# A change to a kernel

A Trainium2 kernel in raw Bass. Each change is traced through the code before it is run; then its result is given, and at the end why.

## The inputs

From the reference program:

~~~python
kernel_name = 'mk_hybrid_d2_jaxref_r8_fc8d51'
~~~

The reference program's inputs, by name, type and shape:

~~~text
L0_attn_a_x: float32 [1, 2048, 128]
L0_attn_a_W_DQ: float32 [128, 32]
L0_attn_a_W_UQ: float32 [32, 128]
L0_attn_a_W_QR: float32 [32, 64]
L0_attn_a_W_DKV: float32 [128, 32]
L0_attn_a_W_UK: float32 [32, 128]
L0_attn_a_W_UV: float32 [32, 128]
L0_attn_a_W_KR: float32 [128, 4]
L0_attn_a_W_O: float32 [128, 128]
L0_attn_b_W_write: float32 [128, 128]
L0_attn_b_W_read: float32 [128, 128]
L0_attn_b_decay: float32 []
L0_attn_b_log_alpha: float32 []
L0_ffn_index_b: int32 [256]
L0_ffn_index_t: int32 [256]
L0_ffn_sw1: float32 [64, 128]
L0_ffn_sb1: float32 [64]
L0_ffn_sw2: float32 [64, 128]
L0_ffn_sb2: float32 [64]
L0_ffn_sw3: float32 [128, 64]
L0_ffn_sb3: float32 [128]
L0_ffn_s_ln_g: float32 [64]
L0_ffn_s_ln_b: float32 [64]
L0_ffn_sg_w: float32 [1, 128]
L0_ffn_sg_b: float32 [1]
L0_ffn_eg_w: float32 [8, 128]
L0_ffn_eg_b: float32 [8]
L0_ffn_exp_bias: float32 [8]
L0_ffn_ew1: float32 [8, 64, 128]
L0_ffn_eb1: float32 [8, 64]
L0_ffn_ew2: float32 [8, 64, 128]
L0_ffn_eb2: float32 [8, 64]
L0_ffn_ew3: float32 [8, 128, 64]
L0_ffn_eb3: float32 [8, 128]
L0_ffn_sel_ln_g: float32 [64]
L0_ffn_sel_ln_b: float32 [64]
L1_attn_a_Wq: float32 [1024, 128]
L1_attn_a_Wk: float32 [1024, 128]
L1_attn_a_Wv: float32 [1024, 128]
L1_attn_a_Wo: float32 [128, 1024]
L1_attn_a_bo: float32 [128]
L1_attn_b_W_qkv: float32 [384, 128]
L1_attn_b_W_out: float32 [128, 128]
L1_ffn_gate_w: float32 [8, 128]
L1_ffn_gate_bias: float32 [8]
L1_ffn_w1: float32 [8, 256, 128]
L1_ffn_w2: float32 [8, 128, 256]
L1_ffn_w3: float32 [8, 256, 128]
L1_ffn_sw1: float32 [256, 128]
L1_ffn_sw2: float32 [128, 256]
L1_ffn_sw3: float32 [256, 128]
~~~

## The kernel

This version passes the check below. Parts that the changes do not touch are left out, as marked.

~~~python
import itertools
from contextlib import ExitStack
import numpy as np
import concourse.bass as bass
from concourse import mybir
ACT = mybir.ActivationFunctionType
ALU = mybir.AluOpType
F32 = mybir.dt.float32
BF16 = mybir.dt.bfloat16
I32 = mybir.dt.int32
F32R = mybir.dt.float32r
AX = mybir.AxisListType
P = 128
S = 2048
T = S // P
G = 4
NB = 512
SPLIT = 4
XO = 4
EPS = 1e-5
STAGES = 8
NH, DH, DR, DL = 16, 8, 4, 32
DQK = DH + DR
# ... lines 24 to 26 left out
NE, FH, M = 8, 64, 256
CD = 64
NX, GI = 9, 256
PARTS = [(0, 0), (0, 1), (1, 0)]
ROWS = [0, 12, 24]
ROWN = 36
# ... lines 33 to 35 left out
        self.tensor, self.words, self.native, self.at = tensor, words, native, 0
    def reset(self):
        self.at = 0
    def take(self, *shape, dtype=None):
        n = int(np.prod(shape))
        words = n if dtype is not BF16 else n // 2
        view = self.tensor[:, self.at:self.at + words]
        self.at += words
        assert self.at <= self.words, (self.at, self.words)
        if dtype not in (None, self.native):
            view = view.bitcast(dtype)
        if len(shape) > 1:
            names = "abcde"[:len(shape)]
            view = view.rearrange(f"p ({' '.join(names)}) -> p {' '.join(names)}",
                                  **{c: n for c, n in zip(names, shape)})
        return view
def program(nc, I, out):
    ctx = ExitStack()
    with ctx:
        def sb(name, shape, dt=F32):
            return ctx.enter_context(nc.sbuf_tensor(name, shape, dt))
        def sem(name):
            return ctx.enter_context(nc.semaphore(name))
        pair = [ctx.enter_context(nc.psum_tensor(f"pair{i}", [P, 2, NB], F32)) for i in range(4)]
        bank = [pair[i // 2][:, i % 2, :] for i in range(8)]
        x = sb("x", [P, T, P])
        xn = sb("xn", [P, T, P])
        xnT = sb("xnT", [P, XO + S])
        ident = sb("ident", [P, P])
# ... lines 65 to 72 left out
        ROUND = 4 * S + 2 * WEIGHTS
        ARENA = 46500 - ROUND
        LATER_AT = 18804
        arena = Arena(sb("arena", [P, ARENA]), ARENA)
        rounded = Arena(sb("rounded", [P, ROUND], F32R), ROUND, F32R)
        xr = rounded.take(2, S)
# ... lines 79 to 95 left out
        def xtile(t):
            return slice(XO + P * t, XO + P * (t + 1))
# ... lines 98 to 132 left out
        def ln_low_group(pool, k, g):
            if k == 7 and g < G - 1:
                pool.wait_ge(g_whi, 3 + g + 1)
            else:
                pool.wait_ge(ln_xnT, 4 * k + g + 1)
            pool.tensor_tensor(xr[:, 1, NB * g:NB * (g + 1)], xnT[:, xcol(g)],
                               xr[:, 0, NB * g:NB * (g + 1)].bitcast(F32), ALU.subtract).then_inc(ln_lo, 1)
# ... lines 140 to 159 left out
        def ln_group_scalar(act, k, g, home=None, high=True):
# ... lines 161 to 164 left out
            act.activation(xnT[:, xcol(g)], home[:, :], ACT.Copy).then_inc(ln_xnT, 1)
# ... lines 166 to 171 left out
        arena.at = T * NH * 32
# ... lines 173 to 187 left out
        arena.at = fold_words
# ... lines 189 to 193 left out
        arena.at = mla_words
# ... lines 195 to 198 left out
        arena.at = mla_words
# ... lines 200 to 275 left out
        def mla_load(sp):
            sp.wait_ge(m_zeroed, 2)
            for half in range(2):
                cols = slice(S // 2 * half, S // 2 * (half + 1))
                for rows in (slice(0, 32), slice(64, 96)):
                    sp.dma_start(cosT[rows, cols], I["cosT"][rows, cols]).then_inc(a_cos[half], 16)
                    sp.dma_start(sinT[rows, cols], I["sinT"][rows, cols]).then_inc(a_cos[half], 16)
            sp.dma_start(m_wo, I["WO"]).then_inc(a_wo2, 16)
        def mla_sync(sp):
# ... lines 285 to 292 left out
            def back(g):
# ... lines 294 to 297 left out
                for side in range(2):
                    for c in range(3):
                        for i in range(2):
                            rows = 48 * (g % 2) + DQK * i
# ... lines 302 to 313 left out
        def rope_add(pool, rows, half, b):
            cols = slice(NB * b, NB * (b + 1))
            pool.tensor_tensor(z[rows, half, cols], z[rows, half, cols], ropes[rows, b % 2], ALU.add).then_inc(a_z, 1)
        def mla_gpsimd(pool, loop_hook):
# ... lines 318 to 323 left out
            for m, (kind, n, h) in enumerate(RING):
# ... lines 325 to 329 left out
                elif kind == "scores":
# ... lines 331 to 333 left out
                    if masked[n]:
                        pool.wait_ge(a_clip, clip_to[m])
                        pool.affine_select(out=pring[:, r, :, c:c + P], in_=pring[:, r, :, c:c + P],
                                           compare_op=ALU.is_ge, fill=0.0, base=0,
                                           pattern=[[0, 2], [1, P]], channel_multiplier=-1).then_inc(a_mask, 1)
                    if h == 1:
                        loop_hook(n)
        def mla_select_gpsimd(pool):
# ... lines 342 to 345 left out
            pool.affine_select(out=low, in_=low, compare_op=ALU.is_ge, fill=0.0, base=-ROWS[1],
                               pattern=[[-64, 2], [-DQK, 2]], channel_multiplier=1).then_inc(m_zeroed, 1)
            pool.wait_ge(m_zeroed, 4)
            pool.affine_select(out=low, in_=low, compare_op=ALU.is_ge, fill=0.0, base=ROWS[1] + DQK - 1,
                               pattern=[[64, 2], [DQK, 2]], channel_multiplier=-1).then_inc(m_zeroed, 1)
# ... lines 351 to 360 left out
        def mla_fold_scalar(act):
# ... lines 362 to 365 left out
            act.activation(m_wv, bank[2][:, 0:P], ACT.Copy).then_inc(a_folded, 1)
        def mla_scalar(act):
            def value_copy(g):
                act.wait_ge(a_v, g + 1)
                act.activation(vpad[:, 4 * g:4 * g + 4, :, 0:DH],
                               bank[6 + g % 2][:, :].rearrange("p (t h d) -> p t h d", t=4, h=NH),
                               ACT.Copy).then_inc(a_vcopied, 1)
# ... lines 373 to 376 left out
            for m, (kind, n, h) in enumerate(RING):
# ... lines 378 to 383 left out
                if kind == "turned":
                    act.activation(attnT, home[m][:, 0, :], ACT.Copy).then_inc(a_exp, 1)
                elif kind == "xnT":
                    act.activation(xnT[:, xcol(h)], home[m][:, 0, :], ACT.Copy).then_inc(a_exp, 1)
                elif kind == "scores":
# ... lines 389 to 393 left out
                    act.activation(pring[:, r % 6, :, c:NB], home[m][:, :, c:NB], ACT.Exp,
                                   scale=float(1.0 / np.sqrt(np.float32(DQK)))).then_inc(a_exp, 1)
# ... lines 396 to 400 left out
                else:
# ... lines 402 to 404 left out
                    act.activation(parts[0:CP, c % 2, :, 0, :], home[m][0:CP, :, :], ACT.Copy).then_inc(a_exp, 1)
# ... lines 406 to 408 left out
            act.activation(oT[:, 0], bank[7][:, :], ACT.Copy).then_inc(a_atc, 1)
            ffn_centred_scalar(act, 1)
        def mla_vector(dve):
# ... lines 412 to 430 left out
            for b in range(G):
# ... lines 432 to 434 left out
                rope(b, pair[b % 3]).then_inc(a_rope, 1)
# ... lines 436 to 441 left out
            def norm_block(j):
# ... lines 443 to 445 left out
                dve.reciprocal(rdenA[:, :].rearrange("p (i h) -> p i h", i=4), o[:, :, :, DH]).then_inc(a_rden, 1)
# ... lines 447 to 453 left out
            for m, (kind, n, h) in enumerate(RING):
# ... lines 455 to 482 left out
                elif kind == "compact":
                    c = compacts.index((kind, n, h))
                    dve.tensor_tensor(parts[0:CP, c % 2, :, 1, :], home[m][0:CP, :, :],
                                      parts[0:CP, c % 2, :, 0, :].bitcast(F32), ALU.subtract).then_inc(a_clip, 1)
# ... lines 487 to 504 left out
        def mla_fold_tensor(pe):
            pe.wait_ge(a_w, 64)
            pe.matmul(bank[0][:, 0:2 * HR], m_dqT[0:DL, :], m_qr2[0:DL, :]).then_inc(a_fold, 1)
            pe.transpose(bank[1][:, 0:DL], m_dkvT[0:DL, :], ident[0:DL, 0:DL]).then_inc(a_fold, 1)
            pe.matmul(bank[2][:, 0:P], m_dkvT[0:DL, :], m_uv[0:DL, :]).then_inc(a_fold, 1)
        def mla_tensor(pe):
# ... lines 511 to 545 left out
            def twist(m):
                _, _, b = RING[m]
                free(m)
                pe.matmul(home[m][0:64, 0, :], m_wab[:, 2, 0:64], xnT[:, xcol(b)]).then_inc(a_scores, 1)
            def prepare(m):
# ... lines 551 to 556 left out
                for side in range(2):
                    rows = slice(64 * side, 64 * side + 64)
# ... lines 559 to 583 left out
            def scores(n):
# ... lines 585 to 590 left out
                for h in range(2):
                    m = place[("scores", n, h)]
                    free(m)
                    for i in range(2):
                        rows = slice(64 * i, 64 * i + ROWN)
# ... lines 596 to 598 left out
            def values(n):
# ... lines 600 to 607 left out
                for head in range(4):
                    r = 2 * n + head // 2
                    ins = pe.matmul(bank[6 + j % 2][32 * head:32 * head + DH + 1, c:NB], vpad[:, kt, 4 * g + head, :],
                                    pring[:, r % 6, head % 2, c:NB], start=(kt == 0), stop=(n == last_unit[(g, qb)]),
                                    tile_position=(0, 32 * head))
# ... lines 613 to 683 left out
        arena.at = resid_words
        f_i1, f_i2 = arena.take(2, M + 2), arena.take(M + 2)
        arena.at = resid_words
        f_bt = arena.take(2, NE + 1, FH, dtype=BF16)
        arena.at = resid_words
# ... lines 689 to 835 left out
        def ffn_centred_scalar(act, part):
# ... lines 837 to 840 left out
            else:
                act.wait_ge(f_fold, 3)
                act.activation(f_w3[0:FH, 4, :], bank[5][0:FH, 0:P], ACT.Copy).then_inc(f_fold, 1)
# ... lines 844 to 859 left out
        def ffn_scalar(act, rep):
            act.wait_ge(f_gath, rep + 1)
            act.activation(f_xm, bank[4][:, 0:M], ACT.Copy).then_inc(f_xmc, 1)
# ... lines 863 to 880 left out
            for m in range(2):
# ... lines 882 to 887 left out
                act.activation(f_moe[:, m, :], bank[5 + 2 * m][:, P:2 * P], ACT.Copy).then_inc(f_moc, 1)
# ... lines 889 to 891 left out
        def ffn_vector(dve, rep):
# ... lines 893 to 937 left out
            dve.tensor_tensor(sc[:, LOG], bank[5][:, 0:2 * (NE + 1)].rearrange("p (m e) -> p m e", m=2),
                              f_bg.unsqueeze(1).broadcast_to([P, 2, NE + 1]), ALU.add).then_inc(f_lg, 1)
# ... lines 940 to 992 left out
        def ffn_gather(pe, rep, g):
# ... lines 994 to 999 left out
            if rep == 0 and g == 1:
                pe.wait_ge(f_fold, 2)
                pe.matmul(bank[5][0:FH, 0:P], f_mid[0:FH, 0:FH], f_w3[0:FH, 4, :])
                for kt in range(5):
                    rows = P if kt < 4 else FH
# ... lines 1005 to 1011 left out
        def ffn_tensor(pe, rep):
# ... lines 1013 to 1051 left out
            def turn_chosen(m):
# ... lines 1053 to 1055 left out
                pe.transpose(bank[5 + 2 * m][0:FH + NE + 1, 0:P], f_z[:, m, 4 * P:], ident[:, :]).then_inc(f_zturn, 1)
            def chosen_out(m):
                pe.wait_ge(f_zc, 2 * rep + m + 1)
                for kt in range(5):
                    rows = P if kt < 4 else FH + NE + 1
# ... lines 1061 to 1089 left out
        arena.at = later_words
# ... lines 1091 to 1096 left out
        arena.at = keep_words
# ... lines 1098 to 1127 left out
        def dla_gpsimd(pool):
# ... lines 1129 to 1132 left out
            pool.iota(b_expoi[:, 2 * P + 1:2 * P + 2], [[1, 1]], base=P, channel_multiplier=0).then_inc(b_iota, 1)
            pool.wait_ge(b_iota, 3)
            pool.affine_select(out=b_pow[:, 0:P], in_=b_pow[:, 0:P], compare_op=ALU.is_ge, fill=0.0, base=-1,
                               pattern=[[1, P]], channel_multiplier=-1).then_inc(b_iota, 1)
            for g in range(G):
                pool.wait_ge(ln_xnT, 8 + g + 1)
                pool.tensor_tensor(b_xdec[:, 4 * g:4 * g + 4, :], xnT[:, xcol(g)].rearrange("p (t n) -> p t n", t=4),
                                   b_pow[:, P:2 * P].unsqueeze(1).broadcast_to([P, 4, P]), ALU.mult).then_inc(b_xd, 1)
# ... lines 1141 to 1168 left out
        def dla_vector(dve):
# ... lines 1170 to 1181 left out
            for g in range(G):
                dve.wait_ge(b_scm, g + 1)
                dve.tensor_tensor(b_sm2[:, 4 * g:4 * g + 4, :], bank[g][:, :].rearrange("p (t n) -> p t n", t=4),
                                  b_pow[:, 0:P].unsqueeze(1).broadcast_to([P, 4, P]), ALU.mult).then_inc(b_smd, 1)
# ... lines 1186 to 1198 left out
        def dla_tensor(pe):
# ... lines 1200 to 1202 left out
            for g in range(G):
                pe.wait_ge(ln_xnT, 8 + g + 1)
                for i in range(4):
                    ins = pe.matmul(bank[g][:, P * i:P * (i + 1)], xnT[:, xtile(4 * g + i)], b_wv)
# ... lines 1207 to 1209 left out
                for i in range(4):
                    ins = pe.transpose(bank[4 + g % 2][:, P * i:P * (i + 1)], xnT[:, shifted(4 * g + i)], ident[:, :])
                ins.then_inc(b_wt, 1)
            for g in range(G):
                pe.wait_ge(b_vc, g + 1)
                for i in range(4):
                    t = 4 * g + i
                    ins = pe.matmul(bank[g][:, P * i:P * (i + 1)], xnT[:, shifted(t)], xnT[:, xtile(t)])
# ... lines 1218 to 1235 left out
        arena.at = LATER_AT
# ... lines 1237 to 1241 left out
        c_wvT = arena.take(NH, CD)
        c_woT = arena.take(NH // 2, P)
        c_bo = arena.take(P)
        c_wnat_words = arena.at
        c_wnat = arena.take(2, NH // 2, P)
        rounded.at = 4 * S
        g_w = [rounded.take(NX * GI) for _ in range(3)]
        g_wlo = [rounded.take(NX * GI) for _ in range(3)]
        later_load = sem("later_load")
        qk_load = sem("qk_load")
        g_stage = [sem(f"g_stage{i}") for i in range(2)]
        g_split = sem("g_split")
        def later_weights(sp):
            sp.wait_ge(x_ready, 4)
            sp.dma_start(c_wqkT, I["C_wqkT"]).then_inc(qk_load, 16)
            sp.dma_start(d_w, I["D_w"]).then_inc(later_load, 16)
            sp.dma_start(g_gw, I["G_gw"]).then_inc(later_load, 16)
            sp.dma_start(g_gb, I["G_gb"].partition_broadcast(P)).then_inc(later_load, 16)
            sp.dma_start(g_pref, I["F_pref"].partition_broadcast(P)).then_inc(later_load, 16)
            sp.wait_ge(x_ready, 16)
            sp.dma_start(c_wnat, I["C_wnat"]).then_inc(later_load, 16)
            sp.dma_start(c_bo, I["C_bo"].partition_broadcast(P)).then_inc(later_load, 16)
# ... lines 1264 to 1279 stand in the diff
        c_diag = arena.take(2 * NH)
        c_rr = arena.take(2 * NH)
        c_ch = arena.take(NH)
        c_ones = arena.take(P)
        c_mask = arena.take(P)
        c_cnt = arena.take(P)
        c_cnti = arena.take(P, dtype=I32)
# ... lines 1287 to 1298 stand in the diff
        c_kv = arena.take(NH, CD)
        c_vhT = arena.take(NH // 2, P)
        assert arena.at >= ffn_words
        c_wqkT = arena.take(2, NH * CD)
        arena.at -= 2 * NH * CD
        c_s = arena.take(NH, P)
        work_words = arena.at
        arena.at = raw_words
        g_raw = arena.take(2, NX * GI)
        arena.at = work_words
        c_wr = []
# ... lines 1310 to 1315 stand in the diff
        c_consts = sem("c_consts")
        c_qk = sem("c_qk")
        c_sqd = sem("c_sqd")
# ... lines 1319 to 1324 stand in the diff
        c_apc = sem("c_apc")
        c_whi = sem("c_whi")
        c_wlo = sem("c_wlo")
# ... lines 1328 to 1333 left out
        c_vhd = sem("c_vhd")
        c_kvm = sem("c_kvm")
        c_kvd = sem("c_kvd")
# ... lines 1337 to 1373 stand in the diff
                xg = x[:, 4 * g:4 * g + 4, :]
                ins = pool.tensor_tensor(xg, xg, c_bo.unsqueeze(1).broadcast_to([P, 4, P]), ALU.add)
# ... lines 1376 to 1387 stand in the diff
                for i in range(4):
                    hs = slice(4 * i, 4 * i + 4)
                    pool.wait_ge(c_apc, 4 * t + i + 1)
                    if t:
                        pool.wait_ge(c_dm, t)
                    pool.tensor_tensor(c_z[:, hs, :], c_a[:, hs, :],
                                       c_cum[:, P * t:P * (t + 1)].unsqueeze(1).broadcast_to([P, 4, P]), ALU.mult
                                       ).then_inc(c_zd, 1)
                if t and t % 4 == 0:
# ... lines 1397 to 1402 stand in the diff
                act.activation(c_wr[side][:, 0], c_wqkT[:, side], ACT.Copy).then_inc(c_whi, 1)
        def cla_scalar(act):
            ln_group_scalar(act, 4, 0)
            ln_group_scalar(act, 4, 1)
            for n in range(2 * T):
                if n in (2, 4):
                    ln_group_scalar(act, 4, n // 2 + 1)
                act.wait_ge(c_qk, n + 1)
                if n >= 2:
# ... lines 1412 to 1422 stand in the diff
                        act.wait_ge(c_num, 4 * t)
                        act.wait_ge(c_zd, 4 * t)
# ... lines 1425 to 1434 stand in the diff
                act.activation(c_v[:, t % 2].rearrange("p (a h) d -> p a (h d)", a=2), pair[2][:, :, :],
# ... lines 1436 to 1448 stand in the diff
                dve.tensor_tensor(c_wr[side][:, 1], c_wqkT[:, side], c_wr[side][:, 0].bitcast(F32), ALU.subtract
                                  ).then_inc(c_wlo, 1)
        def cla_vector(dve):
            c = lambda ins: link(dve, dve_done, "dve_done", ins)
            for n in range(2 * T):
                dve.wait_ge(c_sqd, n + 1)
                side, t = divmod(n, T)
                dve.tensor_reduce(c_n2[:, t, NH * side:NH * (side + 1)],
                                  c_sq[:, n % 2, :].rearrange("p (h d) -> p h d", d=CD), AX.X, ALU.add
                                  ).then_inc(c_n2d, 1)
            dve.wait_ge(c_n2d, 2 * T)
            dve.tensor_reduce(c_mx, c_n2.rearrange("p t h -> p h t"), AX.X, ALU.max).then_inc(c_norm, 1)
            dve.wait_ge(c_consts, 2)
            dve.tensor_copy(c_cnt, c_cnti)
            dve.wait_ge(c_norm, 2)
            dve.tensor_reduce(c_r[0:2 * NH, 0:1], bank[4][0:2 * NH, 0:P], AX.X, ALU.max).then_inc(c_norm, 1)
            dve.wait_ge(c_norm, 4)
            dve.tensor_scalar(c_diag[0:2 * NH, :], ident[0:2 * NH, 0:2 * NH], c_r[0:2 * NH, 1:2], None, ALU.mult
                              ).then_inc(c_norm, 1)
            dve.wait_ge(c_norm, 6)
            c(dve.tensor_copy(c_rr, bank[4][:, 128:128 + 2 * NH]))
            c(dve.tensor_tensor(c_ch, c_rr[:, 0:NH], c_rr[:, NH:2 * NH], ALU.mult))
            for n, i in enumerate(A_ORDER):
# ... lines 1472 to 1474 left out
                dve.tensor_tensor(hs, bank[i].rearrange("p (h n) -> p h n", h=4),
                                  ch.unsqueeze(2).broadcast_to([P, 4, P]), ALU.mult).then_inc(c_asd, 1)
            dve.wait_ge(ln_xnT, 20)
            def running_sum(g):
                if g:
                    dve.wait_ge(c_cumd, g)
                dve.tensor_tensor_scan(c_cum[:, NB * g:NB * (g + 1)], xnT[:, xcol(g)], c_zero[:, 0:NB],
                                       c_cum[:, NB * g - 1:NB * g] if g else 0.0, ALU.add, ALU.add).then_inc(c_cumd, 1)
# ... lines 1483 to 1492 stand in the diff
                    dve.wait_ge(c_consts, 3)
                dve.wait_ge(c_out, t + 1)
                ins = dve.tensor_tensor(x[:, t, :], bank[7][:, 0:P], x[:, t, :], ALU.add)
                ins.then_inc(x_ready if t % 4 == 3 else c_xadd, 1)
            for t in range(T):
                for i in range(4):
                    hs = slice(4 * i, 4 * i + 4)
# ... lines 1500 to 1502 left out
                    dve.tensor_tensor(c_ar[:, 1, hs, :], bank[i].rearrange("p (h n) -> p h n", h=4),
                                      c_ar[:, 0, hs, :].bitcast(F32), ALU.subtract).then_inc(c_alo, 1)
                if t:
                    outputs(t - 1)
                for i in range(4):
                    hs = slice(4 * i, 4 * i + 4)
                    dve.wait_ge(c_scm, 4 * t + i + 1)
                    dve.scalar_tensor_tensor(c_s[:, hs, :], bank[i].rearrange("p (h n) -> p h n", h=4), 1.0,
                                             c_mask.unsqueeze(1).broadcast_to([P, 4, P]), ALU.add, ALU.mult
# ... lines 1512 to 1514 left out
                else:
                    for g in range(1, G):
                        running_sum(g)
# ... lines 1518 to 1524 stand in the diff
                        ln_moment(dve, 5, g)
                    elif phase == 1:
                        ln_normalise(dve, 5, g)
                    elif phase == 3:
                        gate_steps(dve, 0, g, (0,), bank[5])
                if t in (8, 12):
# ... lines 1531 to 1539 stand in the diff
                        dve.wait_ge(c_kvm, 4 * t + i + 1)
                        own = bank[i][:, 0:4 * CD].rearrange("p (h d) -> p h d", h=4)
                        if t:
# ... lines 1543 to 1550 stand in the diff
            moe_low(dve, 0, 0)
            update(T - 1)
            ln_moment(dve, 5, G - 1)
# ... lines 1554 to 1558 left out
        def cla_tensor(pe):
# ... lines 1560 to 1562 left out
            for n in range(2 * T):
# ... lines 1564 to 1572 left out
                for a in range(2):
                    for q, (v, w) in enumerate(PARTS):
                        ins = pe.matmul(pair[(n + 2) % 3][:, a, :], xr[:, v, P * t:P * (t + 1)],
                                        c_wr[side][:, w, NB * a:NB * (a + 1)], start=(q == 0), stop=(q == 2))
                ins.then_inc(c_qk, 1)
            pe.wait_ge(c_sqd, 2 * T - 2)
            pe.wait_ge(later_load, LATER)
            for n, i in enumerate(A_ORDER):
                if n == 2:
                    pe.wait_ge(c_sqd, 2 * T)
                rows = slice(CD * (i // 2), CD * (i // 2 + 1))
                for j in range(4):
                    ins = pe.matmul(bank[i][:, P * j:P * (j + 1)], c_wnat[rows, 0, 4 * (i % 2) + j, :],
                                    c_wnat[rows, 1, 4 * (i % 2) + j, :])
                ins.then_inc(c_am, 1)
                if n == 2:
                    pe.wait_ge(c_norm, 1)
                    pe.transpose(bank[4][0:2 * NH, 0:P], c_mx, ident[:, :]).then_inc(c_norm, 1)
            pe.wait_ge(c_norm, 5)
            pe.matmul(bank[4][:, 128:128 + 2 * NH], c_ones[0:2 * NH, :], c_diag[0:2 * NH, :]).then_inc(c_norm, 1)
            ends = c_cum.rearrange("p (t n) -> p t n", n=P)[:, 0:T - 1, P - 1]
            def ends_of_chunks():
                pe.wait_ge(c_cumd, G)
                for j in range(NH // 2):
                    ins = pe.matmul(bank[5][:, T * j + 1:T * (j + 1)], c_wvT[:, 2 * j:2 * j + 2, :], ends)
                ins.then_inc(c_norm, 1)
            def project(t):
                for i in range(4):
                    if t == 0:
                        pe.wait_ge(c_asd, (3, 4, 4, 4)[i])
                    elif t < T:
                        pe.wait_ge(c_kvd, 4 * (t - 1) + i + 1)
# ... lines 1605 to 1624 stand in the diff
                    ins = pe.matmul(bank[7][:, 0:P], c_vhT[:, j, :], c_woT[:, j, :], start=(j == 0), stop=(j == NH // 2 - 1))
# ... lines 1626 to 1643 stand in the diff
                pe.wait_ge(c_vc, t + 1)
                if t >= 6 and t % 4 == 2:
                    ln_group_tensor(pe, 5, (t - 6) // 4, bank[5])
# ... lines 1647 to 1650 left out
                for j in range(NH // 2):
# ... lines 1652 to 1656 left out
                    if t:
                        for i in range(2):
                            pe.matmul(o[CD * i:CD * (i + 1), :], c_kv[:, 2 * j + i, :], c_a[:, 2 * j + i, :],
                                      start=True, stop=False, tile_position=(0, CD * i))
                    if j % 2 == 0:
                        pe.wait_ge(c_scd, 4 * t + j // 2 + 1)
                    for i in range(2):
                        ins = pe.matmul(o[CD * i:CD * (i + 1), :], c_v[:, t % 2, 2 * j + i, :], c_s[:, 2 * j + i, :],
# ... lines 1665 to 1685 stand in the diff
        g_wb0 = arena.take(NE, NB)
        g_s = arena.take(3, NB)
        g_yT = arena.take(2, NB)
        assert arena.at <= 8576
        arena.at = 8576
# ... lines 1691 to 1693 left out
        arena.at = c_wnat_words
# ... lines 1695 to 1699 left out
        rounded.at = XR_WORDS
        g_hh = rounded.take(4, 2, NB)
# ... lines 1702 to 1719 left out
        STEPS = [(b, e) for b in range(G) for e in range(NX)]
        HALVES = [(b, e, i) for b, e in STEPS for i in range(2)]
        NHALF = len(HALVES)
        ends = {b: max(m for m, h in enumerate(HALVES) if h[0] == b) for b in range(G)}
        begins = {b: min(m for m, h in enumerate(HALVES) if h[0] == b) for b in range(G)}
# ... lines 1725 to 1729 left out
        def gate_logits(pe, rep, part, home):
            pe.wait_ge(ln_xnT, 20 + 8 * rep + part + 1)
            for i in range(4):
                ins = pe.matmul(home[:, NE * i:NE * (i + 1)], xnT[:, xtile(4 * part + i)], g_gw)
            ins.then_inc(g_gate, 1)
        def gate_turn(pe, rep, part, home):
            pe.wait_ge(g_wtd, 4 * rep + part + 1)
            pe.transpose(home[0:4 * NE, 0:P], g_wt[:, part].rearrange("p e t -> p (e t)"), ident[:, :]).then_inc(g_wtt, 1)
        def gate_exponent(act, rep, part):
            ts = slice(4 * part, 4 * part + 4)
            act.wait_ge(g_gd, 4 * rep + part + 1)
            act.activation(g_lg[:, 2, ts], g_lg[:, 1, ts], ACT.Exp).then_inc(g_ge, 1)
        def gate_turned(act, rep, part, home):
            act.wait_ge(g_wtt, 4 * rep + part + 1)
            act.activation(g_wT[0:4 * NE, part, :], home[0:4 * NE, 0:P], ACT.Copy).then_inc(g_wTd, 1)
        def gate_steps(dve, rep, part, steps, home=None):
            c = lambda ins: link(dve, dve_done, "dve_done", ins)
            ts = slice(4 * part, 4 * part + 4)
# ... lines 1748 to 1757 left out
            if 0 in steps:
# ... lines 1759 to 1761 left out
                dve.tensor_tensor(L[:, 1], lg, over(red[:, 0]), ALU.subtract).then_inc(g_gd, 1)
            if 1 in steps:
                dve.wait_ge(g_ge, 4 * rep + part + 1)
                c(dve.tensor_reduce(red[:, 1], L[:, 2], AX.X, ALU.add))
                c(dve.reciprocal(red[:, 2], red[:, 1]))
# ... lines 1767 to 1777 left out
        def moe_up(pe, rep, m):
# ... lines 1779 to 1783 left out
            for a in range(2):
# ... lines 1785 to 1788 left out
                for q, (w, v) in enumerate(PARTS):
                    source = (g_w, g_wlo)[w][a]
                    ins = pe.matmul(bank[mm % 2] if a == 0 else bank[2 + mm % 4],
                                    source[:, GI * e + P * i:GI * e + P * (i + 1)],
                                    xr[:, v, NB * b:NB * (b + 1)], start=(q == 0), stop=(q == 2))
# ... lines 1794 to 1800 left out
        def moe_high(act, rep, m):
# ... lines 1802 to 1805 left out
            act.activation(g_hh[:, mm % 4, 0, :], bank[2 + mm % 4], ACT.Copy).then_inc(g_hi, 1)
# ... lines 1807 to 1815 left out
        def moe_low(dve, rep, m):
            mm = NHALF * rep + m
            dve.wait_ge(g_hi, mm + 1)
            dve.tensor_tensor(g_hh[:, mm % 4, 1, :], bank[2 + mm % 4], g_hh[:, mm % 4, 0, :].bitcast(F32),
                              ALU.subtract).then_inc(g_lo, 1)
        def moe_sync(sp, rep):
# ... lines 1822 to 1824 left out
            def get(b):
                sp.wait_ge(g_wst, 16 * (4 * rep + b + 1))
                if b >= 2:
                    sp.wait_ge(g_sw, NWEIGHTED * rep + weighted[ends[b - 2]])
                elif rep == 0 and b == 0:
                    sp.wait_ge(c_dm, T)
                elif rep == 0:
                    sp.wait_ge(x_ready, 20)
                else:
                    sp.wait_ge(g_sw, NWEIGHTED)
                for q in range(4):
                    if 4 * rep + b:
                        sp.wait_ge(g_wbl[q], 16 * (4 * rep + b))
                    src = g_wd[rep, b, 8 * q:8 * (q + 1), :].rearrange("r n -> (r n)")
# ... lines 1839 to 1843 left out
        def moe_gpsimd(pool, rep):
            for m, (b, e, i) in enumerate(HALVES):
# ... lines 1846 to 1857 left out
        def moe_scalar(act, rep):
            k = 5 + 2 * rep
            def result(b):
# ... lines 1861 to 1863 left out
                act.activation(g_yT[:, b % 2, :], bank[6 + b % 2], ACT.Copy).then_inc(g_yc, 1)
# ... lines 1865 to 1908 left out
        def moe_tensor(pe, rep):
# ... lines 1910 to 1916 left out
            def down(m):
# ... lines 1918 to 1920 left out
                if m == begins[b]:
                    if b == 0:
                        if rep == 1:
# ... lines 1924 to 1929 stand in the diff
                        pe.wait_ge(x_ready, 4 * k + b - 1)
                for q, (w, v) in enumerate(PARTS):
                    source = (g_w, g_wlo)[w][2]
                    ins = pe.matmul(bank[6 + b % 2], source[:, GI * e + P * i:GI * e + P * (i + 1)], g_hh[:, mm % 4, v, :],
                                    start=(m == begins[b] and q == 0), stop=(m == ends[b] and q == 2))
                ins.then_inc(g_dn, 1)
            def turn(b):
                pe.wait_ge(g_yc, 4 * rep + b + 1)
                for i in range(4):
                    ins = pe.transpose(bank[6 + b % 2][:, P * i:P * (i + 1)], g_yT[:, b % 2, P * i:P * (i + 1)], ident[:, :])
# ... lines 1940 to 1962 left out
        rounded.at = XR_WORDS
        d_aT = rounded.take(2, S)
        d_v = arena.take(T, P)
        d_p = arena.take(2, S)
# ... lines 1967 to 1982 left out
        SC7 = float(np.float32(1.0) / np.sqrt(np.float32(P)))
        def soft_scalar(act):
            act.wait_ge(d_fold, 1)
            act.activation(d_a, bank[0][:, 0:P], ACT.Copy)
            act.activation(d_b, bank[0][:, P:2 * P], ACT.Copy).then_inc(d_fold, 1)
            for n in range(8):
                act.wait_ge(d_pre, n + 1)
                dst = d_aT[:, 0, NB * n:NB * (n + 1)] if n < 4 else d_v[:, 4 * (n - 4):4 * (n - 3), :].rearrange("p t n -> p (t n)")
                act.activation(dst, bank[n % 4], ACT.Copy).then_inc(d_prec, 1)
            def turned(t):
                for i in range(2):
# ... lines 1994 to 1997 left out
                    act.activation(d_pT[:, i, :], bank[4 + i], ACT.Copy).then_inc(d_trA, 1)
# ... lines 1999 to 2014 left out
            def keep_high(g):
                act.activation(xr[:, 0, NB * g:NB * (g + 1)], xnT[:, xcol(g)], ACT.Copy).then_inc(g_whi, 1)
# ... lines 2017 to 2021 left out
        def soft_vector(dve):
# ... lines 2023 to 2043 left out
            for n in range(4):
                dve.wait_ge(d_prec, n + 1)
                dve.tensor_tensor(d_aT[:, 1, NB * n:NB * (n + 1)], bank[n],
                                  d_aT[:, 0, NB * n:NB * (n + 1)].bitcast(F32), ALU.subtract).then_inc(d_low, 1)
            for t in range(T):
                for a in range(2):
                    dve.wait_ge(d_s, 2 * t + a + 1)
                    dve.tensor_reduce(d_m[:, t, a:a + 1], pair[a][:, :, :], AX.XY, ALU.max).then_inc(d_max, 1)
# ... lines 2052 to 2177 left out
        def _(pool):
            pool.memset(cosT, 1.0).then_inc(m_zeroed, 1)
            pool.memset(ident[:, :], 0.0).then_inc(ident_done, 1)
            pool.memset(mhalf[:, :], -0.5).then_inc(ident_done, 1)
            pool.wait_ge(ident_done, 2)
            pool.affine_select(out=ident[:, :], in_=ident[:, :], compare_op=ALU.not_equal, fill=1.0, base=0,
                               pattern=[[-1, P]], channel_multiplier=1).then_inc(ident_done, 1)
# ... lines 2185 to 2289 left out
def host_layout(inputs):
# ... lines 2291 to 2339 left out
    for kt in range(4):
        for half in range(2):
            rows = slice(FH * half, FH * (half + 1))
# ... lines 2343 to 2351 left out
    for name, rows in (("F_ib", f("L0_ffn_index_b")), ("F_it", f("L0_ffn_index_t"))):
# ... lines 2353 to 2383 left out
~~~

## The check

Each version is built for the chip and then run in the instruction-level simulator with its race detector on. The run must end, and the outputs must be finite and agree with the reference within bounds. A version can fail by a data race, a semaphore race, a deadlock, NaN or inf, wrong values, a read of memory that it has not written, or a refusal by the build. The simulator fills memory that was never written with NaN and refuses most reads of bytes that still belong to an earlier tile.

## Change 1, to the kernel above

~~~diff
--- before.py
+++ after.py
@@ -1264,16 +1264,16 @@
             sp.dma_start(c_wvT, I["C_wvT"]).then_inc(later_load, 16)
             sp.dma_start(c_woT, I["C_woT"]).then_inc(later_load, 16)
             for j in range(3):
-                if j == 2:
-                    sp.wait_ge(g_split, 1)
                 source = I["G_w13"][:, j].rearrange("p e h -> p (e h)") if j < 2 else I["G_w2"].rearrange("p e a n -> p (e a n)")
-                sp.dma_start(g_raw[:, j % 2, :], source).then_inc(g_stage[j % 2], 16)
+                sp.dma_start(raw_of(j), source).then_inc(g_stage[j % 2], 16)
         LATER = 128
         arena.reset()
         c_as = arena.take(NH, P)
         c_sq = arena.take(2, NH * CD)
         arena.at -= 2 * NH * CD
         c_z = arena.take(NH, P)
+        c_vs = arena.take(NH // 2, T)
+        arena.at -= T * NH // 2
         c_n2 = arena.take(T, 2 * NH)
         c_mx = arena.take(2 * NH)
         c_r = arena.take(4)
@@ -1287,12 +1287,8 @@
         c_cum = arena.take(S)
         c_zero = arena.take(NB)
         arena.at -= NB
-        c_rep = arena.take(NH // 2, P)
-        c_den = arena.take(2, P)
-        arena.at += S - (NH // 2 + 2) * P
-        c_unit = arena.take(4, 32)
-        c_sel = arena.take(NH // 2, P)
-        c_vs = arena.take(NH // 2, T)
+        c_rep = arena.take(2, NB)
+        g_raw2 = arena.take(NX * GI)
         raw_words = arena.at
         c_v = arena.take(2, NH, CD)
         c_a = arena.take(NH, P)
@@ -1310,6 +1306,8 @@
         for words in (4 * S + 2 * NX * GI, 4 * S + 5 * NX * GI):
             rounded.at = words
             c_wr.append(rounded.take(2, NH * CD))
+        rounded.at = 4 * S + 2 * NX * GI
+        c_wvr = rounded.take(2, NH * CD)
         rounded.at = XR_WORDS
         c_ar = rounded.take(2, NH, P)
         assert arena.at <= LATER_AT, arena.at
@@ -1319,6 +1317,8 @@
         c_n2d = sem("c_n2d")
         c_norm = sem("c_norm")
         c_cumd = sem("c_cumd")
+        c_wvd = sem("c_wvd")
+        c_rcd = sem("c_rcd")
         c_am = sem("c_am")
         c_asd = sem("c_asd")
         c_apm = sem("c_apm")
@@ -1337,37 +1337,26 @@
         c_zd = sem("c_zd")
         c_dm = sem("c_dm")
         c_rdd = sem("c_rdd")
-        c_rpm = sem("c_rpm")
-        c_rpc = sem("c_rpc")
         c_out = sem("c_out")
         c_xadd = sem("c_xadd")
         g_whi = sem("g_whi")
+        raw_of = lambda j: g_raw[:, j] if j < 2 else g_raw2
         def split_high(act, j):
             act.wait_ge(g_stage[j % 2], 16 * (j // 2 + 1))
-            act.activation(g_w[j], g_raw[:, j % 2, :], ACT.Copy).then_inc(g_whi, 1)
-        def split_low(pool, j, c=slice(0, NX * GI)):
+            act.activation(g_w[j], raw_of(j), ACT.Copy).then_inc(g_whi, 1)
+        def split_low(pool, j):
             pool.wait_ge(g_whi, j + 1)
-            ins = pool.tensor_tensor(g_wlo[j][:, c], g_raw[:, j % 2, c], g_w[j][:, c].bitcast(F32), ALU.subtract)
-            if c.stop == NX * GI:
-                ins.then_inc(g_split, 1)
+            pool.tensor_tensor(g_wlo[j], raw_of(j), g_w[j].bitcast(F32), ALU.subtract).then_inc(g_split, 1)
         A_ORDER = (2, 3, 0, 1)
         def cla_gpsimd(pool):
             pool.wait_ge(x_ready, 16)
             pool.memset(c_ones, 1.0)
             pool.memset(c_zero, 0.0)
             pool.memset(c_mask, 1.0)
-            pool.memset(c_unit, 0.0)
-            for j in range(NH // 2):
-                row = 32 * (j // 2) + 2 * (j % 2)
-                pool.tensor_copy(c_sel[:, j].rearrange("p (h n) -> p h n", h=2),
-                                 ident[:, row:row + 2].unsqueeze(2).broadcast_to([P, 2, CD]))
             pool.iota(c_cnti, [[1, P]], base=1, channel_multiplier=0).then_inc(c_consts, 1)
             pool.wait_ge(c_consts, 1)
             pool.affine_select(out=c_mask, in_=c_mask, compare_op=ALU.is_ge, fill=0.0, base=0,
-                               pattern=[[1, P]], channel_multiplier=-1)
-            for j in range(4):
-                ins = pool.memset(c_unit[:, j, j:j + 1], 1.0)
-            ins.then_inc(c_consts, 1)
+                               pattern=[[1, P]], channel_multiplier=-1).then_inc(c_consts, 1)
             pool.wait_ge(later_load, LATER)
             pool.wait_ge(ln_xn, 20)
             for g in range(G):
@@ -1376,12 +1365,11 @@
             ins.then_inc(c_consts, 1)
             for j in range(2):
                 split_low(pool, j)
-            pool.wait_ge(c_qk, 2 * T)
-            split_low(pool, 2, slice(0, 1536))
+            pool.wait_ge(c_wvd, 1)
+            pool.tensor_tensor(c_wvr[:, 1], c_wvT.rearrange("p h d -> p (h d)"), c_wvr[:, 0].bitcast(F32), ALU.subtract
+                               ).then_inc(c_wvd, 1)
             pool.wait_ge(c_norm, 3)
             pool.tensor_tensor(c_r[0:2 * NH, 1:2], c_r[0:2 * NH, 0:1], mhalf[0:2 * NH, 0:1], ALU.pow).then_inc(c_norm, 1)
-            pool.wait_ge(c_asd, 1)
-            split_low(pool, 2, slice(1536, NX * GI))
             for t in range(T):
                 if t % 4 == 0:
                     pool.wait_ge(c_cumd, t // 4 + 1)
@@ -1397,6 +1385,7 @@
                     ln_rstd_group(pool, 5, t // 4 - 1)
                 if t >= 6 and t % 4 == 2:
                     ln_low_group(pool, 5, (t - 6) // 4)
+            split_low(pool, 2)
         def cla_high(act):
             act.wait_ge(qk_load, 16)
             for side in range(2):
@@ -1412,11 +1401,14 @@
                     act.wait_ge(c_n2d, n - 1)
                 act.activation(c_sq[:, n % 2, :].rearrange("p (a n) -> p a n", a=2), pair[(n + 2) % 3][:, :, :],
                                ACT.Square).then_inc(c_sqd, 1)
-                if n in (12, 18, 26):
-                    split_high(act, (12, 18, 26).index(n))
+                if n == 22:
+                    act.wait_ge(later_load, LATER)
+                    act.activation(c_wvr[:, 0], c_wvT.rearrange("p h d -> p (h d)"), ACT.Copy).then_inc(c_wvd, 1)
+                if n in (12, 18):
+                    split_high(act, (12, 18).index(n))
             for t in range(T):
                 if t == 0:
-                    act.wait_ge(g_split, 3)
+                    act.wait_ge(g_split, 2)
                 for i in range(4):
                     act.wait_ge(c_apm, 4 * t + i + 1)
                     if t:
@@ -1425,10 +1417,6 @@
                     src = bank[i].rearrange("p (h n) -> p h n", h=4)
                     act.activation(c_a[:, 4 * i:4 * i + 4, :], src, ACT.Copy)
                     act.activation(c_ar[:, 0, 4 * i:4 * i + 4, :], src, ACT.Copy).then_inc(c_apc, 1)
-                if t:
-                    act.wait_ge(c_rpm, t)
-                    act.activation(c_rep.rearrange("p (a j) n -> p a (j n)", a=2), pair[2][:, :, :], ACT.Copy
-                                   ).then_inc(c_rpc, 1)
                 act.wait_ge(c_vm, t + 1)
                 if t >= 2:
                     act.wait_ge(c_kvm, 4 * (t - 1))
@@ -1436,13 +1424,13 @@
                                ACT.Copy).then_inc(c_vc, 1)
                 if t >= 6 and t % 4 == 2:
                     ln_group_scalar(act, 5, (t - 6) // 4, bank[5])
+                if t == T - 1:
+                    split_high(act, 2)
                 if t in (7, 11, 15):
                     gate_exponent(act, 0, (t - 7) // 4)
                 if t == 12:
                     gate_turned(act, 0, 0, bank[5])
             moe_silu(act, 0, 0)
-            act.wait_ge(c_rpm, T)
-            act.activation(c_rep.rearrange("p (a j) n -> p a (j n)", a=2), pair[2][:, :, :], ACT.Copy).then_inc(c_rpc, 1)
         def cla_low(dve):
             for side in range(2):
                 dve.wait_ge(c_whi, side + 1)
@@ -1483,10 +1471,11 @@
             running_sum(0)
             def outputs(t):
                 dve.wait_ge(c_num, 4 * t + 4)
-                dve.wait_ge(c_rpc, t + 1)
+                dve.wait_ge(c_rcd, t + 1)
                 for j in range(NH // 2):
                     ins = dve.scalar_tensor_tensor(c_vhT[:, j, :], bank[6 + j // 4][:, P * (j % 4):P * (j % 4 + 1)],
-                                                   c_vs[:, j, t:t + 1], c_rep[:, j, :], ALU.add, ALU.mult)
+                                                   c_vs[:, j, t:t + 1], c_rep[:, j // 4, P * (j % 4):P * (j % 4 + 1)],
+                                                   ALU.add, ALU.mult)
                 ins.then_inc(c_vhd, 1)
             def update(t):
                 if t == 0:
@@ -1518,7 +1507,8 @@
                     dve.memset(c_vs[:, :, 0:1], 0.0)
                     dve.wait_ge(c_norm, 7)
                     dve.tensor_copy(c_vs[:, :, 1:T],
-                                    bank[5][:, 0:T * NH // 2].rearrange("p (j t) -> p j t", t=T)[:, :, 1:T])
+                                    bank[5][:, 0:T * NH // 2].rearrange("p (j t) -> p j t", t=T)[:, :, 1:T]
+                                    ).then_inc(c_norm, 1)
                 if t >= 4:
                     g, phase = t // 4 - 1, t % 4
                     if phase == 0:
@@ -1531,9 +1521,6 @@
                     gate_steps(dve, 0, t // 4 - 2, (1, 2))
                 if t in (9, 13):
                     gate_steps(dve, 0, t // 4 - 2, (3, 4))
-                dve.wait_ge(c_dm, t + 1)
-                c(dve.scalar_tensor_tensor(c_den[:, 0], bank[4][:, 0:P], float(P * t), c_cnt, ALU.add, ALU.add))
-                dve.reciprocal(c_den[:, 1], c_den[:, 0]).then_inc(c_rdd, 1)
                 if t < T - 1:
                     for i in range(4):
                         hs = slice(4 * i, 4 * i + 4)
@@ -1543,8 +1530,16 @@
                             dve.wait_ge(c_kvd, 4 * t)
                             dve.tensor_tensor(c_kv[:, hs, :], own, c_kv[:, hs, :], ALU.add).then_inc(c_kvd, 1)
                         else:
-                            dve.wait_ge(g_split, 3)
+                            dve.wait_ge(g_split, 2)
                             dve.tensor_copy(c_kv[:, hs, :], own).then_inc(c_kvd, 1)
+                dve.wait_ge(c_dm, t + 1)
+                for a in range(2):
+                    dve.scalar_tensor_tensor(c_rep[:, a].rearrange("p (j n) -> p j n", j=4),
+                                             bank[4 + a].rearrange("p (j n) -> p j n", j=4), float(P * t),
+                                             c_cnt.unsqueeze(1).broadcast_to([P, 4, P]), ALU.add, ALU.add
+                                             ).then_inc(c_rdd, 1)
+                dve.wait_ge(c_rdd, 2 * t + 2)
+                dve.reciprocal(c_rep, c_rep).then_inc(c_rcd, 1)
             outputs(T - 1)
             moe_times(dve, 0, 0)
             moe_times(dve, 0, 1)
@@ -1605,20 +1600,22 @@
                     for j in range(4):
                         ins = pe.matmul(bank[i][:, P * j:P * (j + 1)], c_as[:, 4 * i + j, :], xnT[:, xtile(t)])
                     ins.then_inc(c_apm, 1)
-            def repeat(t):
-                pe.wait_ge(c_rdd, t + 1)
+            def sums(t):
                 if t >= 6 and t % 4 == 2:
                     pe.wait_ge(ln_xnT, 20 + (t - 6) // 4 + 1)
                 if t >= 7 and t % 4 == 3:
                     pe.wait_ge(g_gd, (t - 7) // 4 + 1)
                 if t == 12:
                     pe.wait_ge(g_wTd, 1)
-                for q in range(NH // 4):
-                    for a in range(2):
-                        rows, j = slice(CD * a, CD * (a + 1)), 4 * a + q
-                        ins = pe.matmul(bank[4 + a][:, P * q:P * (q + 1)], c_sel[rows, j], c_den[rows, 1],
-                                        tile_position=(CD * a, 0))
-                ins.then_inc(c_rpm, 1)
+                if t == 0:
+                    pe.wait_ge(c_norm, 8)
+                for j in range(NH // 2):
+                    if j % 2 == 0:
+                        pe.wait_ge(c_zd, 4 * t + j // 2 + 1)
+                    for i in range(2):
+                        ins = pe.matmul(bank[4 + j // 4][CD * i:CD * (i + 1), P * (j % 4):P * (j % 4 + 1)],
+                                        c_ones[:, 0:CD], c_z[:, 2 * j + i, :], tile_position=(0, CD * i))
+                ins.then_inc(c_dm, 1)
             def finish(t):
                 pe.wait_ge(c_vhd, t + 1)
                 for j in range(NH // 2):
@@ -1626,18 +1623,20 @@
                 ins.then_inc(c_out, 1)
             for t in range(T):
                 project(t)
-                if t:
-                    repeat(t - 1)
                 for i in range(4):
                     pe.wait_ge(c_alo, 4 * t + i + 1)
                     for q, (v, w) in enumerate(PARTS):
                         ins = pe.matmul(bank[i], xr[:, v, P * t:P * (t + 1)], c_ar[:, w, 4 * i:4 * i + 4, :],
                                         start=(q == 0), stop=(q == 2))
                     ins.then_inc(c_scm, 1)
-                if t:
-                    pe.wait_ge(c_rpc, t)
+                if t == 0:
+                    pe.wait_ge(c_wvd, 2)
                 for a in range(2):
-                    ins = pe.matmul(pair[2][:, a, :], xnT[:, xtile(t)], c_wvT[:, 8 * a:8 * (a + 1), :])
+                    if t:
+                        pe.wait_ge(c_rdd, 2 * (t - 1) + a + 1)
+                    for q, (v, w) in enumerate(PARTS):
+                        ins = pe.matmul(bank[4 + a], xr[:, v, P * t:P * (t + 1)], c_wvr[:, w, NB * a:NB * (a + 1)],
+                                        start=(q == 0), stop=(q == 2))
                 ins.then_inc(c_vm, 1)
                 if t:
                     finish(t - 1)
@@ -1665,21 +1664,15 @@
                                         start=(t == 0), stop=True, tile_position=(0, CD * i))
                     if j % 2 == 1:
                         ins.then_inc(c_num, 1)
-                pe.wait_ge(c_zd, 4 * t + 4)
-                for j in range(4):
-                    for i in range(4):
-                        ins = pe.matmul(bank[4][32 * i:32 * (i + 1), 0:P], c_unit[:, j, :], c_z[:, 4 * i + j, :],
-                                        start=(j == 0), stop=(j == 3), tile_position=(0, 32 * i))
-                ins.then_inc(c_dm, 1)
                 if t == 0:
                     ends_of_chunks()
+                sums(t)
                 if t < T - 1:
                     for i in range(4):
                         pe.matmul(bank[i][:, 0:4 * CD], xn[:, t, :], c_v[:, t % 2, 4 * i:4 * i + 4, :]).then_inc(c_kvm, 1)
             moe_up(pe, 0, 0)
-            repeat(T - 1)
             moe_up(pe, 0, 1)
-            pe.wait_ge(c_rpc, T)
+            pe.wait_ge(c_rdd, 2 * T)
             moe_up(pe, 0, 2)
             finish(T - 1)
         arena.reset()
@@ -1924,6 +1917,7 @@
                             pe.wait_ge(g_gd, 4 * rep + 3)
                         else:
                             pe.wait_ge(c_vhd, T)
+                            pe.wait_ge(g_split, 3)
                     elif b == 1:
                         pe.wait_ge(g_wTd, 4 * rep + 4)
                     else:
~~~

### Trace

1. Hunks in order.
 - `later_weights`: removes `sp.wait_ge(g_split, 1)` before the j = 2 load and sends that load to `raw_of(2)` = `g_raw2`; semaphore `g_stage[j % 2]` stays.
 - Arena: `c_vs` moves onto the start of `c_n2`; `c_den`, `c_unit` and `c_sel` go; `c_rep` becomes (2, NB); `g_raw2` is new.
 - Rounded arena: `c_wvr` at 4*S + 2*NX*GI. New semaphores are `c_wvd` and `c_rcd`; `c_rpm` and `c_rpc` go.
 - `split_high` and `split_low` use `raw_of`. The gpsimd stream loses the piecewise split 2, gains the low part of `c_wvr`, and ends with `split_low(pool, 2)`.
 - Scalar: `c_wvr` high at n = 22; `split_high(2)` at t = 15; `c_rep` copies go.
 - Vector: `outputs` waits on `c_rcd`; `c_norm` reaches 8; sums are read from banks 4 and 5.
 - Tensor: `repeat` becomes `sums`; V is a three-part product into banks 4 and 5; tail waits change.
 - `down`: an added wait `g_split` 3.

2. Arena sizes. The old run from `c_rep` was 2048 (rep, den, padding) + 128 (`c_unit`) + 1024 (`c_sel`) + 128 (`c_vs`) = 3328 words. The new run is `c_rep` 1024 + `g_raw2` 2304 = 3328 words. `raw_words` is unchanged, so no space is gained or lost.

3. Does `c_wvr` overwrite live weights? It starts at the same word as `c_wr[0]` and has the same 2048 words. Side 0 is read by PE for n = 0..15. The scalar write comes at n = 22, after `act.wait_ge(c_qk, n + 1)` = 23, so those reads have ended. Scalar first waits `later_load` at LATER, so `c_wvT` has landed. Gpsimd makes the low half after `c_wvd` 1, and PE waits `c_wvd` 2 at t = 0. At t = 15 `split_high(2)` writes `g_w[2]` over it, after scalar waited `c_vm` 16, which follows every V matmul. This closes.

4. Banks 4 and 5 across a trip. At t = 0 `ends_of_chunks` writes bank 5 and brings `c_norm` to 7; vector copies it and brings 8; `sums(0)` waits 8. `sums(t)` also stands behind `pe.wait_ge(c_vc, t + 1)`, so scalar has emptied V. At t = 1, V waits `c_rdd` 1 and 2, the vector reads of banks 4 and 5. At t = 6 the normalisation in bank 5 is awaited through `ln_xnT` 21, at t = 7 the gate through `g_gd` 1, and at t = 12 through `g_wTd` 1. The last reads give `c_rdd` 32, awaited before `moe_up(pe, 0, 2)`. PSUM order holds on the printed lines.

5. Could the new order deadlock? PE issues `sums(t)` before the `c_kvm` matmuls; vector takes `c_kvm` first and `c_dm` second. Vector's `c_kvm` wait needs only PE progress, and `sums` needs only `c_zd`, whose t-th trip waits `c_dm` t. `split_low(pool, 2)` follows the whole gpsimd loop and needs `g_whi` 3, from scalar at t = 15. No cycle appears.

6. Vector's own dependences: the two `c_rep` writes bring `c_rdd` to 2t + 2, which vector awaits before `dve.reciprocal`; `outputs` then waits `c_rcd` t + 1. The read-after-write pairs are covered. `c_zero` shares `c_rep`'s first 512 words, and its scans stand in the t = 0 body; the first `c_rep` write comes after vector's wait for `c_norm` 7, which PE signals behind its wait for `c_cumd` G.

7. The load semaphore. The SP loop now issues j = 0, 1, 2 with nothing between. j = 0 adds 16 to `g_stage[0]`, j = 1 to `g_stage[1]`, and j = 2 adds 16 to `g_stage[0]` again. At n = 12 scalar executes `act.wait_ge(g_stage[0], 16)` for j = 0 and reads `g_raw[:, 0]`. Can part of that 16 come from load 2? The Trainium skill's DMA page states that a DMA's 16 is made of increments by engines that finish independently, that two DMAs in flight sharing a semaphore can let the wait pass before the first has landed, and that completion is not FIFO per issuing engine.
 Nine increments of load 0 plus seven of load 2 meet the wait while seven engines of load 0 are unfinished. In the earlier code `g_split` 1 implied `split_low(0)`, hence `g_whi` 1, hence that the wait on 16 was already past before load 2 was issued. That line is gone.

8. Does another wait restore the order? Scalar up to n = 12 waits `ln` signals, `c_qk` and `c_n2d`, and `cla_high` waits `qk_load`; none is signalled by load 0. The `later_load` wait now stands at n = 22, and it counts other transfers anyway. `split_high(1)` uses `g_stage[1]`, with one load, and `split_high(2)` waits 32, which needs both full loads. Only the wait on 16 is ambiguous, and it is so on every schedule.

9. The moved `c_vs`. It starts at word 2048 + 2048 = 4096, with 128 words. After the later `arena.reset()`, `g_wb0` takes 8 × 512 = 4096 words, so `g_s` starts at 4096, on top of `c_vs`. Does anything write `g_s` before `outputs(T - 1)` reads `c_vs`? Scalar calls `moe_silu(act, 0, 0)` right after its loop, while vector may still be in `outputs(15)`. The body of `moe_silu` is left out, so which buffer it writes, and any wait there, stay undecided. This is a second possible fault, a data race, later in the run.

10. Weighing. Steps 3 to 6 close. Step 7 is a fault on printed lines: one wait on `g_stage[0]` that increments from two unordered loads can meet. It is met early, at n = 12, ahead of the possible `c_vs` overlap. The forecast is a semaphore race on `g_stage[0]`.

Verdict before the run: it fails with a semaphore race (chance of passing: 6 in 100).

### Result

The version failed with a semaphore race.

~~~text
SemaphoreRace: Activation (I-2599) waits for semaphore $189 g_stage0 >= 16, which can be met by SP (I-162) (incremented it to 16) and also by SP (I-164) (incremented it to 32): on hardware the wait may pass after either.
~~~

## Trying a fix

Step 7 found it: I-2599 is scalar's wait for 16 on `g_stage0`; I-162 and I-164 are loads 0 and 2. A third semaphore keeps load 2 early. Step 9's overlap, and likely `g_raw2` past word 8576, lost their ordering too; both get waits.

~~~diff
--- before.py
+++ after.py
@@ -1250,5 +1250,5 @@
         later_load = sem("later_load")
         qk_load = sem("qk_load")
-        g_stage = [sem(f"g_stage{i}") for i in range(2)]
+        g_stage = [sem(f"g_stage{i}") for i in range(3)]
         g_split = sem("g_split")
         def later_weights(sp):
@@ -1266,5 +1266,5 @@
             for j in range(3):
                 source = I["G_w13"][:, j].rearrange("p e h -> p (e h)") if j < 2 else I["G_w2"].rearrange("p e a n -> p (e a n)")
-                sp.dma_start(raw_of(j), source).then_inc(g_stage[j % 2], 16)
+                sp.dma_start(raw_of(j), source).then_inc(g_stage[j], 16)
         LATER = 128
         arena.reset()
@@ -1343,5 +1343,5 @@
         raw_of = lambda j: g_raw[:, j] if j < 2 else g_raw2
         def split_high(act, j):
-            act.wait_ge(g_stage[j % 2], 16 * (j // 2 + 1))
+            act.wait_ge(g_stage[j], 16)
             act.activation(g_w[j], raw_of(j), ACT.Copy).then_inc(g_whi, 1)
         def split_low(pool, j):
@@ -1431,4 +1431,5 @@
                 if t == 12:
                     gate_turned(act, 0, 0, bank[5])
+            act.wait_ge(c_vhd, T)
             moe_silu(act, 0, 0)
         def cla_low(dve):
@@ -1824,4 +1825,5 @@
                 elif rep == 0:
                     sp.wait_ge(x_ready, 20)
+                    sp.wait_ge(g_split, 3)
                 else:
                     sp.wait_ge(g_sw, NWEIGHTED)
~~~

Each load now has its own count of 16. Scalar's wait for `c_vhd` T puts the last reads of `c_vs` and `c_cnt` before `moe_silu`, and `g_split` 3 ends the reads of `g_raw2` before `get(1)`. Neither wait needs later expert work, so no cycle appears. One more semaphore is used. The main risk is the left-out buffers from word 8576: `g_raw2` spans 8308 to 10612, and gate buffers there would already be written inside the loop. Chance of passing: 66 in 100.

The patched version passed the check.

The run confirms that the patched version passes the simulator check; it was not run on a chip. Separate semaphores cure the reported race and keep load 2 early. The waits on `c_vhd` and `g_split` were not tested alone; both rest on guesses at left-out lines. "lost their ordering too" is false: the change itself created both overlaps, by moving `c_vs` and adding `g_raw2`. The scalar wait gives up overlap of `moe_silu` with `outputs(T - 1)`.

## Why change 1 failed

A wait that counts one of two loads in flight on a shared semaphore is sound only if the increment that it did not count is ordered after the wait, or after the increments that it counted. The deleted `sp.wait_ge(g_split, 1)` gave that order through `split_low(pool, 0)` and `g_whi` 1. The message names the wait that two loads can meet, and the Trainium skill's DMA page describes the hazard of two DMAs in flight on one semaphore. On a chip `g_raw[:, 0]` could be read partly stale and spoil `g_w[0]`; that was not run.

The trace in hindsight. Step 7 decided it, and its split of nine plus seven increments is a valid way to reach 16.

Step 5's clause "`sums` needs only `c_zd`" is false: the printed `sums` also waits `c_norm` 8 at t = 0, and `ln_xnT`, `g_gd` and `g_wTd` on later trips, as step 4 lists. Its finding of no deadlock stands, since the patched version keeps this order and ends.

Step 6 has one false clause: `c_zero`'s "scans stand in the t = 0 body". `running_sum(0)` is called before the t loop; g = 1 to 3 come in it. All four still complete before the first `c_rep` write on Vector: PE waits `c_cumd` G in `ends_of_chunks` before it signals `c_norm` 7, and Vector waits for that 7 ahead of the write, so the closing holds.

Step 8 rests partly on left-out lines of `ln_group_scalar`; the message confirms its finding.

Step 9's sums recount: 2048 + 2048 = 4096 and 8 × 512 = 4096. The words of `c_ones` and `c_cnt` also lie under `g_s`, which the step did not name. The patched version keeps these overlaps and orders `moe_silu` after `c_vhd` T. No run shows whether the overlap raced without that wait, since `moe_silu`'s body is left out and the first run stopped earlier.

To carry over. When a wait before a DMA is removed because its destination became a separate buffer, check whether that wait also kept two loads on one semaphore apart. If they still share it, each increment that a wait does not count must be ordered after that wait, or after the increments that the wait counts.
